# A change to a kernel

A Trainium2 kernel in raw Bass. Each change is traced through the code before it is run; then its result is given, and at the end why.

## The inputs

The reference program's inputs, by name, type and shape:

~~~text
x: float32 [2, 64, 256]
ctx_1024: float32 [2, 1024, 256]
L0_xattn_wq: float32 [1024, 256]
L0_xattn_wk: float32 [256, 256]
L0_xattn_wv: float32 [256, 256]
L0_xattn_wo: float32 [256, 1024]
L0_xattn_q_norm_w: float32 [64]
L0_xattn_k_norm_w: float32 [64]
L0_attn_input_norm_w: float32 [256]
L0_attn_a_log: float32 [256]
L0_attn_c_out: float32 [256]
L0_attn_d_skip: float32 [256]
L0_attn_ff_norm_w: float32 [256]
L0_attn_ff_fc_w: float32 [512, 256]
L0_attn_ff_proj_w: float32 [256, 512]
L0_ffn_router_w: float32 [256, 8]
L0_ffn_router_b: float32 [8]
L0_ffn_W1: float32 [8, 256, 128]
L0_ffn_b1: float32 [8, 128]
L0_ffn_W2: float32 [8, 128, 256]
L0_ffn_b2: float32 [8, 256]
L1_xattn_Wq: float32 [256, 256]
L1_xattn_bq: float32 [256]
L1_xattn_Wk: float32 [256, 256]
L1_xattn_bk: float32 [256]
L1_xattn_Wv: float32 [256, 256]
L1_xattn_bv: float32 [256]
L1_xattn_Wo: float32 [256, 256]
L1_xattn_bo: float32 [256]
L1_attn_Wq: float32 [256, 256]
L1_attn_bq: float32 [256]
L1_attn_Wk: float32 [256, 256]
L1_attn_bk: float32 [256]
L1_attn_Wv: float32 [256, 256]
L1_attn_bv: float32 [256]
L1_attn_Wo: float32 [256, 256]
L1_attn_bo: float32 [256]
L1_ffn_gate_w: float32 [256, 16]
L1_ffn_gate_b: float32 [16]
L1_ffn_shared_wg: float32 [256, 128]
L1_ffn_shared_wu: float32 [256, 128]
L1_ffn_shared_wd: float32 [128, 256]
L1_ffn_experts_wg: float32 [16, 256, 128]
L1_ffn_experts_wu: float32 [16, 256, 128]
L1_ffn_experts_wd: float32 [16, 128, 256]
~~~

## The kernel

This version passes the check below. Parts that the changes do not touch are left out, as marked.

~~~python
from contextlib import ExitStack
import numpy as np
import concourse.bass as bass
from concourse import mybir
ALU = mybir.AluOpType
ACT = mybir.ActivationFunctionType
AX = mybir.AxisListType
F32 = mybir.dt.float32
F32R = mybir.dt.float32r
U32 = mybir.dt.uint32
P = 128
B, T, D = 2, 64, 256
KT = D // P
S = 1024
NKEY = S // P
NCTX = B * NKEY
CHUNK = 512
H0, HK0, D0 = 16, 4, 64
G0 = H0 // HK0
H1, D1 = 16, 16
GRP1 = P // (2 * D1)
TILES = B * H0 // 2
FF = 512
E0, F0 = 8, 128
E1, F1 = 16, 128
LN_EPS, RMS_EPS = 1e-5, 1e-6
FAR = -1e30
ROWS = [("inw", D), ("ffw", D), ("rb", E0),
        ("bo1", D), ("abo", D), ("gb", E1)]
COLS = [("alog", KT), ("cout", KT), ("dskip", KT), ("b1", E0), ("abq", KT), ("abk", KT), ("abv", KT),
        ("bk1", KT), ("bv1", KT), ("bq1", H1 * D1 // 64),
        ("qnw", 1), ("knw", 1)]
CONSTS = [("ident", P), ("headmask", GRP1), ("pairmask", 2 * D1), ("theta0", P), ("iota", E1)]
ROOTS = ["lnA", "lnB", "rmB", "rmC", "lnC", "lnD", "lnE", "lnF"]
KEPT = ["lnA", "n2", "lnC", "lnD", "lnE", "lnF"]
TURNS = ["lnA", "normed", "scan_out", "n2", "lnC", "lnD", "lnE", "lnF"]
def nth(order, name):
    return order.index(name) + 1
def offsets(fields):
    at, out = 0, {}
    for name, n in fields:
        out[name] = (at, n)
        at += n
    return out, at
ROW_AT, NROW = offsets(ROWS)
COL_AT, NCOL = offsets(COLS)
CONST_AT, NCONST = offsets(CONSTS)
def build(nc, t):
    with ExitStack() as ctx:
        known = {}
        def sem(name):
            if name not in known:
                known[name] = nc.alloc_semaphore(name=name)
            return known[name]
        base = -(-nc.sbuf_base // 64) * 64
        top = [base]
        def region(nbytes):
            at = top[0]
            top[0] += -(-nbytes // 32) * 32
            return at
        def place(name, shape, dt, at):
            return nc.alloc_sbuf_tensor_at(name, shape, dt, offset=at)
        def new(name, shape, dt=F32):
            return place(name, shape, dt, region(4 * int(np.prod(shape[1:]))))
        r_ctx = region(4 * 2 * KT * B * S + 4 * 4 * KT * 512)
        ctx_hi = place("ctx_hi", [P, KT, B * S], F32R, r_ctx)
        ctx_lo = place("ctx_lo", [P, KT, B * S], F32R, r_ctx + 4 * KT * B * S)
        r_w = r_ctx + 8 * KT * B * S
        wkv_hi = [place(f"wkv_hi{l}", [P, KT, 512], F32R, r_w + l * 8 * KT * 512) for l in range(2)]
# ... lines 70 to 79 left out
        pt = place("pt", [P, 4, NKEY, 256], F32, r_pt)
        ctx_raw = place("ctx_raw", [P, 4, KT, CHUNK], F32, r_pt)
        wkv_raw = [place(f"wkv_raw{l}", [P, KT, 512], F32, r_pt + 4 * 4 * KT * CHUNK + l * 4 * KT * 512)
                   for l in range(2)]
        w1 = place("w1", [P, KT, E0 * F0], F32, r_pt)
# ... lines 85 to 136 left out
        banks = [ctx.enter_context(nc.psum_tensor(f"bank{i}", [P, 512], F32)) for i in range(4)]
        wide_ps = [ctx.enter_context(nc.psum_tensor(f"wide{i}", [P, 1024], F32)) for i in range(2)]
# ... lines 139 to 142 left out
        def kv_bank(i):
            return banks[i % 4]
        def turn_bank(p):
            return (bank_a, bank_b)[p % 2] if p < NCTX // 2 - 2 else banks[p % 2][:]
        def k1_piece(n):
            return n % 2, slice((n // 2) * 512, (n // 2 + 1) * 512), banks[n % 2]
        def scores(l, i):
            return wide_ps[(i + 1 - l) % 2]
        def moe_bank(n):
            return (bank_a, bank_c, bank_d, bank_b)[n]
        def inv_bank(g):
            return bank_c[:, 0:D] if g == 3 else pv_ps[g % 2][:, D:2 * D]
        def row(name):
            at, n = ROW_AT[name]
            return rows[:, at:at + n]
        def col(name, i, n=1):
            at = COL_AT[name][0] + i
            return cols[:, at:at + n]
        def const(name):
            at, n = CONST_AT[name]
            return consts[:, at:at + n]
        ident = const("ident")
        q1_sb = wide[:, 0:512].rearrange("p (b g t) -> p (b g) t", g=4, b=B)
        def q1_stack(part, x):
            return qstack[part][:].rearrange("p b (g x) t -> p (b g) x t", x=GRP1)[:, :, x]
        small = {}
        def s_(name, n=1):
            if name not in small:
                small[name] = (sum(k for _, k in small.values()), n)
                assert sum(k for _, k in small.values()) <= 400
            at, n = small[name]
            return sm[:, at:at + n]
        def then(eng, ins, name, n=1):
            ins.then_inc(sem(name), 1)
            eng.wait_ge(sem(name), n)
        block = ctx.enter_context(nc.Block())
        def loaded(eng, name):
            eng.wait_ge(sem("dma_" + name), 16)
        @block.sync
        def _(sp):
            def load(name, dst, src):
                sp.dma_start(dst, src).then_inc(sem("dma_" + name), 16)
            load("x", xs[:], t["x"])
            load("wkv0", wkv_raw[0][:], t["wkv0"])
            load("ctx0", ctx_raw[:, 0], t["ctxT"][0])
            load("consts", consts[:], t["consts"])
            load("ctx1", ctx_raw[:, 1], t["ctxT"][1])
            load("wq0", wq0[:], t["wq0"])
            load("ctx2", ctx_raw[:, 2], t["ctxT"][2])
            load("ctx3", ctx_raw[:, 3], t["ctxT"][3])
            load("cols", cols[:], t["cols"])
            load("wkv1", wkv_raw[1][:], t["wkv1"])
            load("rows", rows[:], t["rows"].partition_broadcast(P))
            load("wo0", wo0[:], t["wo0"])
            load("rw0", rw0[:], t["rw0"])
            load("b2", b2[0:E0, :], t["b2"])
            load("wq1", wq1[:], t["wq1"])
            load("wo1", wo1[:], t["wo1"])
            load("gw1", gw1[:], t["gw1"])
            sp.wait_ge(sem("pv0"), 4)
            load("fc", fc[:], t["fc"])
            load("proj", proj[:], t["proj"])
            load("w1", w1[:], t["w1"])
            load("w2", w2[:], t["w2"])
            sp.wait_ge(sem("k1_mm"), 8)
            sp.wait_ge(sem("v1_mm"), NCTX)
            load("watt", watt[:], t["watt"])
            load("wgu0", wgu[:, 0:8], t["wgu"][:, 0:8])
            load("wgu1", wgu[:, 8:17], t["wgu"][:, 8:17])
            sp.wait_ge(sem("score1"), TILES)
            load("wdn", wdn[:], t["wdn"])
            sp.wait_ge(sem("exp_sum"), E1 + 1)
            sp.dma_start(t["out"], xs[:]).then_inc(sem("stored"), 16)
            sp.wait_ge(sem("stored"), 16)
        @block.gpsimd
        def _(pool):
            pool.memset(ksq[:, :, :, D0:D0 + 1], RMS_EPS)
            pool.memset(qsq[:, :, D0:D0 + 1], RMS_EPS).then_inc(sem("eps_set"), 1)
            then(pool, pool.memset(half[:], -0.5), "half_set")
            def rsqrt(name, n=1):
                pool.wait_ge(sem("var"), nth(ROOTS, name))
                pool.tensor_tensor(s_(name + "_rs", n), s_(name + "_ve", n), half[:, 0:n],
                                   ALU.pow).then_inc(sem("root"), 1)
            def key_rsqrt(i):
                pool.wait_ge(sem("kss"), i + 1)
                if i >= 2:
                    pool.wait_ge(sem("kn0"), i - 1)
                pool.tensor_tensor(krs[:, i % 2], kss[:, i % 2], half[:, 0:4],
                                   ALU.pow).then_inc(sem("krs"), 1)
            def ctx_lo_part(hf):
                c, n = 3, CHUNK // 2
                if hf == 0:
                    pool.wait_ge(sem("ctx_hi"), c + 1)
                sl = slice(c * CHUNK + hf * n, c * CHUNK + (hf + 1) * n)
                pool.tensor_tensor(ctx_lo[:, :, sl], ctx_raw[:, c, :, hf * n:(hf + 1) * n],
                                   ctx_hi[:, :, sl].bitcast(F32), ALU.subtract).then_inc(sem("ctx_lo_pool"), 1)
            rsqrt("lnA")
            for i in range(NCTX):
                key_rsqrt(i)
                if i == 3:
                    pool.wait_ge(sem("q_var"), 1)
                if 3 <= i < 7:
                    n = i - 3
                    pool.tensor_tensor(s_("q0_rs", 16)[:, 4 * n:4 * n + 4], s_("q0_ve", 16)[:, 4 * n:4 * n + 4],
                                       half[:, 0:4], ALU.pow).then_inc(sem("q_root"), 1)
                if i in (7, 9):
                    ctx_lo_part((i - 7) // 2)
            pool.wait_ge(sem("wkv_split1"), 1)
            pool.tensor_tensor(wkv_lo[1][:], wkv_raw[1][:], wkv_hi[1][:].bitcast(F32),
                               ALU.subtract).then_inc(sem("wkv_split1"), 1)
            for name in ("lnB", "rmB", "rmC", "lnC", "lnD"):
                rsqrt(name)
            rsqrt("lnE")
            rsqrt("lnF")
        @block.tensor
        def _(pe):
            def kv_mm(i, low=None):
                c = i // 4
                if i == 0 and not low:
                    pe.wait_ge(sem("ctx_hi"), 1)
                    pe.wait_ge(sem("wkv_split0"), 2)
                if i >= 4:
                    pe.wait_ge(sem("kn0"), i - 3)
                    pe.wait_ge(sem("v0"), i - 3)
                sl = slice(i * P, (i + 1) * P)
                parts = [(ctx_hi, wkv_hi[0]), (ctx_hi, wkv_lo[0]), (ctx_lo, wkv_hi[0])]
                for n, (a, w) in enumerate(parts):
                    if low is not None and low != (n == 2):
                        continue
                    if n == 2 and i % 4 == 0 and c < 3:
                        pe.wait_ge(sem("ctx_lo_dve"), c + 1)
                    if n == 2 and i in (12, 14):
                        pe.wait_ge(sem("ctx_lo_pool"), (i - 10) // 2)
                    for k in range(KT):
                        mm = pe.matmul(kv_bank(i)[:], a[:, k, sl], w[:, k, :],
                                       start=(n == 0 and k == 0), stop=(n == 2 and k == KT - 1))
                if low is not False:
                    mm.then_inc(sem("kv_mm0"), 1)
            def k1_mm(n):
                ft, keys, bank = k1_piece(n)
                if n == 0:
                    pe.wait_ge(sem("wkv_split1"), 2)
                if n >= 2:
                    pe.wait_ge(sem("klo1"), 2 * (n - 1))
                else:
                    pe.wait_ge(sem("pv_read0"), 4)
                fs = slice(ft * P, (ft + 1) * P)
                parts = [(wkv_hi[1], ctx_hi), (wkv_lo[1], ctx_hi), (wkv_hi[1], ctx_lo)]
                for m, (w, x) in enumerate(parts):
                    for k in range(KT):
                        mm = pe.matmul(bank[:], w[:, k, fs], x[:, k, keys],
                                       start=(m == 0 and k == 0), stop=(m == 2 and k == KT - 1))
                mm.then_inc(sem("k1_mm"), 1)
            def v1_mm(*tiles):
                for i in tiles:
                    if i == 0:
                        pe.wait_ge(sem("wkv_split1"), 2)
                    if i >= 2:
                        pe.wait_ge(sem("v1"), i - 1)
                    else:
                        pe.wait_ge(sem("pt_even0"), TILES)
                        pe.wait_ge(sem("pt_odd0"), TILES)
                    parts = [(ctx_hi, wkv_hi[1]), (ctx_lo, wkv_hi[1]), (ctx_hi, wkv_lo[1])]
                    for m, (x, w) in enumerate(parts):
                        for k in range(KT):
                            mm = pe.matmul(banks[2 + i % 2][:, 0:D], x[:, k, i * P:(i + 1) * P],
                                           w[:, k, D:2 * D], start=(m == 0 and k == 0),
                                           stop=(m == 2 and k == KT - 1))
                    mm.then_inc(sem("v1_mm"), 1)
            def k_turn(p):
                pe.wait_ge(sem("kn0"), 2 * p + 2)
                if p >= NCTX // 2 - 2:
                    pe.wait_ge(sem("kn0"), NCTX - 2)
                elif p >= 2:
                    pe.wait_ge(sem("klo0"), 2 * (p - 1))
                elif p == 0:
                    pe.wait_ge(sem("kept"), nth(KEPT, "lnA"))
# ... lines 320 to 324 left out
            def turn(name, src, dst_ps):
                pe.wait_ge(sem("turn_in"), nth(TURNS, name))
                for k in range(KT):
                    mm = pe.transpose(dst_ps[:, k * P:(k + 1) * P], src[:, k * P:(k + 1) * P], ident)
                mm.then_inc(sem("turned"), 1)
            def q_turn(n):
                pe.wait_ge(sem("q_ready"), n + 1)
                if n >= 2:
                    pe.wait_ge(sem("q_lo0"), n - 1)
                dst = (bank_c, bank_d)[n % 2].rearrange("p (b h t) -> p b h t", b=B, h=4)
                for j in range(4):
                    mm = pe.transpose(dst[:, :, j, :],
                                      q_twice[:, 4 * n + j].rearrange("p x d -> p (x d)"), ident)
                mm.then_inc(sem("q_turn0"), 1)
            def score(l, i):
                b, r = divmod(i, TILES // B)
                if i == 0 and l == 0:
                    pe.wait_ge(sem("q_lo0"), 4)
                    pe.wait_ge(sem("klo0"), NKEY)
                if i == 1 and l == 0:
                    pe.wait_ge(sem("klo0"), NCTX - 4)
                if i == 8 and l == 0:
                    pe.wait_ge(sem("klo0"), NCTX)
                if i % 8 == 0 and l == 1:
                    pe.wait_ge(sem("klo1"), i + 8)
                if i < 2 and l == 1:
                    pe.wait_ge(sem("q1_lo"), 2 * i + 2)
                if i >= 2:
# ... lines 353 to 362 left out
            def p_turn(l, i):
                pe.wait_ge(sem(f"exp{l}"), i + 1)
                for hf in range(2):
                    if i >= 1:
                        pe.wait_ge(sem(f"pt_{('even', 'odd')[hf]}{l}"), i)
                    else:
                        pe.wait_ge(sem(("kn0", "v1")[l]), NCTX)
                    for j in range(4):
                        kt = 4 * hf + j
                        mm = pe.transpose(tr_ps[hf][:, j * P:(j + 1) * P],
                                          prob[:, i % 3, kt * P:(kt + 1) * P], ident)
                    mm.then_inc(sem(f"p_turn{l}"), 1)
            def inv_spread(l, g):
                pe.wait_ge(sem(f"inv_sum{l}"), g + 1)
                if g >= 2:
                    pe.wait_ge(sem(f"pv_read{l}"), g - 1)
                elif g == 0 and l == 0:
                    pe.wait_ge(sem("klo0"), NCTX)
                    pe.wait_ge(sem("v0"), NCTX)
                elif g == 0:
                    pe.wait_ge(sem("klo1"), 16)
                for j in range(4):
                    if l == 0:
                        half = slice(D0 * (j // 2), D0 * (j // 2 + 1))
                        out = inv_bank(g)[half, (j % 2) * P:(j % 2 + 1) * P]
                        inv = acc[:, D0 * j:D0 * (j + 1)]
                    else:
                        out = inv_bank(g)[32 * j:32 * j + 32, 0:P]
                        inv = acc[:, 32 * j:32 * j + 32]
                    mm = pe.matmul(out, inv, ident, start=True, stop=True)
                mm.then_inc(sem(f"inv_spread{l}"), 1)
            def pv(l, g, part):
                pe.wait_ge(sem(f"pt_even{l}"), 4 * g + 4)
                pe.wait_ge(sem(f"pt_odd{l}"), 4 * g + 4)
                b, hf = divmod(g, 2)
                for kt in range(2 * part, 2 * part + 2):
                    v = vals[:, b * NKEY + kt, :]
                    if l == 0:
                        for j in range(2):
                            mm = pe.matmul(pv_ps[g % 2][64 * j:64 * j + 64, 0:256],
                                           v[:, (2 * hf + j) * D0:(2 * hf + j + 1) * D0],
                                           pt[:, (2 * g + j) % 4, kt, :],
                                           start=(kt == 0), stop=(kt == NKEY - 1))
                    else:
                        for j in range(4):
                            f = P * hf + 32 * j
                            mm = pe.matmul(pv_ps[g % 2][32 * j:32 * j + 32, 0:P], v[:, f:f + 32],
                                           pt[:, (2 * g + j // 2) % 4, kt, (j % 2) * P:(j % 2 + 1) * P],
# ... lines 411 to 413 left out
            def attention(l):
                for i in range(TILES + 6):
                    if i < TILES and (l == 1 or i >= 2):
                        score(l, i)
                    if l == 1 and i == 1:
                        v1_mm(14, 15)
                    if 2 <= i < TILES + 2:
# ... lines 421 to 426 left out
            def linear(out, lhs, rhs, n):
                for k in range(n):
                    mm = pe.matmul(out, lhs(k), rhs(k), start=(k == 0), stop=(k == n - 1))
                return mm
            loaded(pe, "consts")
            turn("lnA", zn, bank_a)
            for low in (False, True):
                for i in range(2):
                    kv_mm(i, low)
            pe.wait_ge(sem("kept"), nth(KEPT, "lnA"))
            loaded(pe, "wq0")
            for n in range(2):
                mm = linear(W1_[:, n * 512:(n + 1) * 512], lambda k: zT[:, k, :],
                            lambda k: wq0[:, k, n * 512:(n + 1) * 512], KT)
            mm.then_inc(sem("q0_mm"), 1)
            for i in range(2, NCTX):
                kv_mm(i)
                if 12 <= i < 16:
                    q_turn(i - 12)
                if i % 2 == 0 and i >= 4:
                    k_turn((i - 4) // 2)
            k_turn(NCTX // 2 - 2)
# ... lines 449 to 451 left out
            attention(0)
            loaded(pe, "wo0")
            for k in range(8):
                if k % 4 == 0:
# ... lines 456 to 469 left out
            pe.wait_ge(sem("kept"), nth(KEPT, "n2"))
            loaded(pe, "fc")
            for j in range(FF // P):
                mm = linear((bank_b, bank_c)[j // 2][:, (j % 2) * P:(j % 2 + 1) * P],
                            lambda k: fc[:, k, j * P:(j + 1) * P], lambda k: zT[:, k, :], KT)
                if j % 2 == 1:
                    mm.then_inc(sem("ff_h"), 1)
            loaded(pe, "proj")
            for k in range(FF // P):
                if k % 2 == 0:
# ... lines 480 to 487 left out
            pe.wait_ge(sem("kept"), nth(KEPT, "lnC"))
            loaded(pe, "rw0")
            linear(bank_b[:, 0:E0], lambda k: zT[:, k, :], lambda k: rw0[:, k, :],
                   KT).then_inc(sem("router_mm"), 1)
            loaded(pe, "w1")
            for e in range(E0):
                mm = linear((bank_c, bank_d)[e // 4][:, (e % 4) * P:(e % 4 + 1) * P],
# ... lines 495 to 498 left out
            pe.transpose(bank_b[0:E0, 0:P], s_("route0", E0), ident).then_inc(sem("route_turn"), 1)
            loaded(pe, "w2")
            for n in range(E0 // 2):
                pe.wait_ge(sem("moe_act"), (2, 4, 8, 8)[n])
# ... lines 503 to 509 left out
                if n == 0:
                    pe.wait_ge(sem("routeT"), 1)
                    loaded(pe, "b2")
                    pe.matmul(bank_b[:, D:2 * D], routeT[0:E0, :], b2[0:E0, :], start=True,
                              stop=True).then_inc(sem("moe_b2"), 1)
# ... lines 515 to 520 left out
            pe.wait_ge(sem("kept"), nth(KEPT, "lnD"))
            loaded(pe, "wq1")
            for g in range(4):
                mm = linear(bank_b[:, g * P:(g + 1) * P], lambda k: wq1[:, k, g * P:(g + 1) * P],
# ... lines 525 to 529 left out
            def wvo_mm(k):
                linear(bank_d[:, k * D:(k + 1) * D], lambda m: watt[:, 2, m, k * P:(k + 1) * P],
                       lambda m: watt[:, 3, m, :], KT).then_inc(sem("wvo_mm"), 1)
            loaded(pe, "wo1")
            loaded(pe, "watt")
            for k in range(KT):
                if k == 1:
# ... lines 537 to 565 left out
            pe.wait_ge(sem("kept"), nth(KEPT, "lnF"))
            loaded(pe, "gw1")
            linear(bank_b[:, 0:E1], lambda k: zT[:, k, :], lambda k: gw1[:, k, :],
                   KT).then_inc(sem("gate_mm"), 1)
            for n in range(E1 + 3):
                if n <= E1:
                    loaded(pe, "wgu0" if n < 8 else "wgu1")
                    if n >= 2:
                        pe.wait_ge(sem("exp_h"), n - 1)
# ... lines 575 to 579 left out
                if n >= 2:
                    m = n - 2
                    if m == 0:
                        loaded(pe, "wdn")
                    pe.wait_ge(sem("exp_h"), m + 1)
                    if m >= 2:
# ... lines 586 to 589 left out
        def _(act):
            def v_copy(i):
                act.wait_ge(sem("kv_mm0"), i + 1)
                if i >= 2:
                    act.wait_ge(sem("kss"), i - 1)
                if i == 0:
                    act.wait_ge(sem("eps_set"), 1)
                act.activation(ksq[:, i % 2, :, 0:D0], kv_bank(i)[:, 0:D].rearrange("p (h d) -> p h d", h=HK0),
                               ACT.Square, scale=D0 ** -0.5).then_inc(sem("ksq"), 1)
                act.activation(vals[:, i], kv_bank(i)[:, D:2 * D], ACT.Copy).then_inc(sem("v0"), 1)
            def k_hi(m):
                p, half = divmod(m, 2)
                act.wait_ge(sem("k_turn0"), p + 1)
                rows_ = slice(64 * half, 64 * half + 64)
                act.activation(kstack[rows_, half::2, 2 * p * P:(2 * p + 2) * P],
                               turn_bank(p)[rows_, :].rearrange("p (h k) -> p h k", h=2),
                               ACT.Copy).then_inc(sem("khi0"), 1)
            def k1_hi(n):
                ft, keys, bank = k1_piece(n)
                act.wait_ge(sem("k1_mm"), n + 1)
                for half in range(2):
                    rows_ = slice(64 * half, 64 * half + 64)
                    act.activation(kstack[rows_, 2 * ft + half, keys], bank[rows_, :], ACT.Identity,
                                   bias=cols[rows_, COL_AT["bk1"][0] + ft:COL_AT["bk1"][0] + ft + 1]
                                   ).then_inc(sem("khi1"), 1)
            def v1_copy(*tiles):
                for i in tiles:
                    act.wait_ge(sem("v1_mm"), i + 1)
                    if i == 0:
                        act.wait_ge(sem("pv0"), 4)
                    act.activation(vals[:, i, :], banks[2 + i % 2][:, 0:D], ACT.Copy).then_inc(sem("v1"), 1)
            def q_hi(n):
                act.wait_ge(sem("q_turn0"), n + 1)
                if n == 0:
                    act.wait_ge(sem("qk_w"), 1)
                act.activation(qstack[0][:, :, 4 * n:4 * n + 4, :],
                               (bank_c, bank_d)[n % 2].rearrange("p (b h t) -> p b h t", b=B, h=4),
                               ACT.Copy, scale=s_("qk_w")).then_inc(sem("q_hi0"), 1)
            def ctx_hi_part(c):
                loaded(act, f"ctx{c}")
                act.activation(ctx_hi[:, :, c * CHUNK:(c + 1) * CHUNK], ctx_raw[:, c],
                               ACT.Copy).then_inc(sem("ctx_hi"), 1)
            def exp(l, i):
                act.wait_ge(sem(f"nmx{l}"), i + 1)
                if i >= 3:
                    act.wait_ge(sem(f"p_turn{l}"), 2 * (i - 2))
                act.activation(prob[:, i % 3], scores(l, i)[:], ACT.Exp, bias=nmx[:, l, i:i + 1],
                               accum_out=sums[:, l, i:i + 1]).then_inc(sem(f"exp{l}"), 1)
            def pt_even(l, i):
                act.wait_ge(sem(f"p_turn{l}"), 2 * i + 1)
                if l == 0 and i == 4:
                    act.wait_ge(sem("wkv_split1"), 2)
                if i >= 8 and i % 4 == 0:
                    act.wait_ge(sem(f"pv{l}"), i // 4 - 1)
                act.activation(pt[:, (i // 2) % 4, 0:4, (i % 2) * P:(i % 2 + 1) * P],
                               tr_ps[0][:].rearrange("p (k q) -> p k q", k=4),
                               ACT.Copy).then_inc(sem(f"pt_even{l}"), 1)
            def attention(l):
                for i in range(TILES + 2):
                    if i >= 2:
                        pt_even(l, i - 2)
                    if i < TILES:
                        exp(l, i)
                    if l == 1 and i == 0:
                        v1_copy(13, 14)
                    if l == 1 and i == 1:
                        v1_copy(15)
            loaded(act, "wkv0")
            act.activation(wkv_hi[0][:], wkv_raw[0][:], ACT.Copy).then_inc(sem("wkv_split0"), 1)
            ctx_hi_part(0)
            ctx_hi_part(1)
            for i in range(NCTX):
                v_copy(i)
                if i >= 5:
                    k_hi(i - 5)
                if i == 1:
                    ctx_hi_part(2)
                    act.wait_ge(sem("q0_mm"), 1)
                    act.activation(qsq[:, :, 0:D0], W1_[:].rearrange("p (h d) -> p h d", h=H0), ACT.Square,
                                   scale=D0 ** -0.5).then_inc(sem("q_sq"), 1)
                if i == 3:
                    ctx_hi_part(3)
                if i == 7:
                    loaded(act, "wkv1")
                    act.activation(wkv_hi[1][:], wkv_raw[1][:], ACT.Copy).then_inc(sem("wkv_split1"), 1)
                if i == 9:
                    loaded(act, "cols")
                    then(act, act.activation(s_("ea", KT), cols[:, 0:KT], ACT.Exp), "decay")
                    act.activation(s_("decay", KT), s_("ea", KT), ACT.Exp,
                                   scale=-1.0).then_inc(sem("decay"), 1)
                if 12 <= i < 16:
                    q_hi(i - 12)
            for m in range(NCTX - 5, NCTX):
                k_hi(m)
            attention(0)
            v1_copy(0, 1)
            k1_hi(0)
            k1_hi(1)
            v1_copy(2, 3, 4, 5, 6)
            k1_hi(2)
            v1_copy(7)
            for n in range(2):
                act.wait_ge(sem("ff_h"), n + 1)
                act.activation(wide[:, n * D:(n + 1) * D], (bank_b, bank_c)[n][:, 0:D], ACT.Tanh,
                               scale=0.5).then_inc(sem("ff_tanh"), 1)
            k1_hi(3)
            k1_hi(4)
            v1_copy(8)
            act.wait_ge(sem("r_nmax"), 1)
            act.activation(s_("r_exp", E0), s_("r_logit", E0), ACT.Exp, bias=s_("r_nmax"),
                           accum_out=s_("r_sum")).then_inc(sem("r_exp"), 1)
            for e in range(E0):
                act.wait_ge(sem("moe_h"), e // 4 + 1)
                act.activation(wide[:, e * P:(e + 1) * P], (bank_c, bank_d)[e // 4][:, (e % 4) * P:(e % 4 + 1) * P],
# ... lines 704 to 709 left out
            for x in range(GRP1):
                act.activation(q1_stack(0, x), q1_sb, ACT.Copy,
                               scale=const("headmask")[:, x:x + 1]).then_inc(sem("q1_hi"), 1)
            k1_hi(7)
            attention(1)
            act.wait_ge(sem("wvo_mm"), 2)
            act.activation(wvo[:].rearrange("p k n -> p (k n)"), bank_d, ACT.Copy).then_inc(sem("wvo_sb"), 1)
            act.wait_ge(sem("att_v"), 1)
            act.activation(att_v, bank_d[:, 0:D], ACT.Copy).then_inc(sem("att_v_sb"), 1)
            act.wait_ge(sem("att_s"), 1)
            for n, (func, scale) in enumerate(((ACT.Relu, 1.0), (ACT.Tanh, 0.5), (ACT.Tanh, 1.0))):
# ... lines 721 to 734 left out
        def _(dve):
            count = [0]
            def link(ins):
                count[0] += 1
                ins.then_inc(sem("dve_link"), 1)
                dve.wait_ge(sem("dve_link"), count[0])
            def layer_norm(name, src, meanwhile=None):
                link(dve.bn_stats(s_("bn", 6), src))
                link(dve.bn_aggr(s_(name + "_mv", 2), s_("bn", 6)))
                dve.tensor_scalar(s_(name + "_ve"), s_(name + "_mv", 2)[:, 1:2], LN_EPS, None,
                                  ALU.add).then_inc(sem("var"), 1)
                if meanwhile is not None:
                    meanwhile()
                dve.wait_ge(sem("root"), nth(ROOTS, name))
                ins = dve.tensor_scalar(zn[:], src, s_(name + "_mv", 2)[:, 0:1], s_(name + "_rs"),
                                        ALU.subtract, ALU.mult)
                if name == "lnB":
                    link(ins)
                else:
                    then(dve, ins, "turn_in", nth(TURNS, name))
            def rms(name, src, out, weight, meanwhile=None):
                dve.tensor_tensor_reduce(scratch[:], src, src, 1.0 / D, RMS_EPS, ALU.mult, ALU.add,
                                         s_(name + "_ve")).then_inc(sem("var"), 1)
                if meanwhile is not None:
                    meanwhile()
                dve.wait_ge(sem("root"), nth(ROOTS, name))
                return dve.scalar_tensor_tensor(out, src, s_(name + "_rs"), weight, ALU.mult, ALU.mult)
            def keep_turned(name, ps):
                dve.wait_ge(sem("turned"), nth(TURNS, name))
                dve.tensor_copy(zT[:].rearrange("p k n -> p (k n)"), ps[:, 0:2 * P]
                                ).then_inc(sem("kept"), 1)
            def low(lo, src, hi, name):
                dve.tensor_tensor(lo, src, hi.bitcast(F32), ALU.subtract).then_inc(sem(name), 1)
            def key_squares(i):
                dve.wait_ge(sem("ksq"), i + 1)
                if i >= 2:
                    dve.wait_ge(sem("krs"), i - 1)
                dve.tensor_reduce(kss[:, i % 2], ksq[:, i % 2], AX.X, ALU.add).then_inc(sem("kss"), 1)
            def key_scale(i):
                dve.wait_ge(sem("krs"), i + 1)
                dve.wait_ge(sem("v0"), i + 1)
                if i >= 4:
                    dve.wait_ge(sem("k_turn0"), (i - 2) // 2)
                dve.tensor_tensor(kn[:, i % 4].rearrange("p (h d) -> p h d", h=4),
                                  kv_bank(i)[:, 0:D].rearrange("p (h d) -> p h d", h=4),
                                  krs[:, i % 2].unsqueeze(2).to_broadcast([P, 4, D0]),
                                  ALU.mult).then_inc(sem("kn0"), 1)
            def k_lo(m):
                p, half = divmod(m, 2)
                dve.wait_ge(sem("khi0"), 2 * p + 2)
                rows_, other = slice(64 * half, 64 * half + 64), slice(64 - 64 * half, 128 - 64 * half)
                keys = slice(2 * p * P, (2 * p + 2) * P)
                dve.tensor_tensor(kstack[other, half::2, keys],
                                  turn_bank(p)[rows_, :].rearrange("p (h k) -> p h k", h=2),
                                  kstack[rows_, half::2, keys].bitcast(F32),
                                  ALU.subtract).then_inc(sem("klo0"), 1)
            def q_lo(n):
                dve.wait_ge(sem("q_hi0"), n + 1)
                out = qstack[1][:, :, 4 * n:4 * n + 4, :].rearrange("p b h t -> p b (h t)")
                dve.scalar_tensor_tensor(out, (bank_c, bank_d)[n % 2].rearrange("p (b n) -> p b n", b=B),
                                         s_("qk_w"),
                                         qstack[0][:, :, 4 * n:4 * n + 4, :].bitcast(F32).rearrange(
                                             "p b h t -> p b (h t)"),
                                         ALU.mult, ALU.subtract).then_inc(sem("q_lo0"), 1)
            def k1_lo(n):
                n, half = divmod(n, 2)
                ft, keys, bank = k1_piece(n)
                dve.wait_ge(sem("khi1"), 2 * n + 1 + half)
                if half == 0:
                    dve.wait_ge(sem("khi1"), 2 * n + 2)
                rows_, other = slice(64 * half, 64 * half + 64), slice(64 - 64 * half, 128 - 64 * half)
                dve.scalar_tensor_tensor(kstack[other, 2 * ft + half, keys], bank[rows_, :],
                                         cols[rows_, COL_AT["bk1"][0] + ft:COL_AT["bk1"][0] + ft + 1],
                                         kstack[rows_, 2 * ft + half, keys].bitcast(F32),
                                         ALU.add, ALU.subtract).then_inc(sem("klo1"), 1)
            def row_max(l, i):
                dve.wait_ge(sem(f"score{l}"), i + 1)
                dve.tensor_reduce(nmx[:, l, i:i + 1], scores(l, i)[:], AX.X, ALU.max,
                                  negate=True).then_inc(sem(f"nmx{l}"), 1)
            def inv_sum(l, g):
# ... lines 815 to 818 left out
                if l == 0:
                    ins = dve.tensor_copy(acc[:].rearrange("p (j d) -> p j d", j=4),
                                          rsum[:].unsqueeze(2).to_broadcast([P, 4, D0]))
                else:
                    ins = dve.tensor_tensor(acc[:, 0:P].rearrange("p (j d) -> p j d", j=4),
                                            rsum[:].unsqueeze(2).to_broadcast([P, 4, 2 * D1]),
# ... lines 825 to 827 left out
            def pt_odd(l, i):
                dve.wait_ge(sem(f"p_turn{l}"), 2 * i + 2)
                if l == 0 and i == 4:
                    dve.wait_ge(sem("wkv_split1"), 2)
                if i >= 8 and i % 4 == 0:
                    dve.wait_ge(sem(f"pv{l}"), i // 4 - 1)
                dve.tensor_copy(pt[:, (i // 2) % 4, 4:8, (i % 2) * P:(i % 2 + 1) * P],
                                tr_ps[1][:].rearrange("p (k q) -> p k q", k=4)
                                ).then_inc(sem(f"pt_odd{l}"), 1)
            def inv_read(l, g):
                dve.wait_ge(sem("inv_spread%d" % l if g == 3 else "pv%d" % l), g + 1)
                if g >= 1:
                    dve.wait_ge(sem(f"pv_read{l}"), g)
                n = (D, P)[l]
                then(dve, dve.tensor_copy(inv_all[:, 0:n], inv_bank(g)[:, 0:n]), "inv_all", 4 * l + g + 1)
            def pv_read(l, g):
                if g != 3:
                    inv_read(l, g)
                dve.wait_ge(sem(f"pv{l}"), g + 1)
                b, hf = divmod(g, 2)
                if l == 0:
                    dve.tensor_tensor(oT[:, 4 * hf:4 * hf + 4, b, :],
                                      pv_ps[g % 2][:, 0:256].rearrange("p (g t) -> p g t", g=4),
                                      inv_all[:].rearrange("p (g t) -> p g t", g=4),
                                      ALU.mult).then_inc(sem("pv_read0"), 1)
                else:
                    link(dve.tensor_tensor(scratch[:, 0:P], pv_ps[g % 2][:, 0:P], inv_all[:, 0:P], ALU.mult))
                    then(dve, dve.scalar_tensor_tensor(oT[:, hf, b, :], scratch[:, 0:T], col("bv1", hf),
                                                       scratch[:, T:2 * T], ALU.add, ALU.add),
                         "pv_read1", g + 1)
            def attention(l):
                for i in range(TILES + 7):
                    if i < TILES and (l == 1 or i >= 2):
                        row_max(l, i)
                    if l == 1 and i == 1:
                        k1_lo(14)
                        k1_lo(15)
                        dve.tensor_tensor(x_bias[:], xs[:], row("bo1"), ALU.add).then_inc(sem("x_bias0"), 1)
                    if 2 <= i < TILES + 2:
                        pt_odd(l, i - 2)
                    if i >= 5 and i % 4 == 1 and i < TILES + 4:
                        inv_sum(l, (i - 5) // 4)
                    if i >= 10 and i % 4 == 2:
                        pv_read(l, (i - 10) // 4)
                    if i == TILES + 3:
                        inv_read(l, 3)
            def route(name, values, n, factor, meanwhile=None):
                top, idx, w = s_(name + "_top", 8), s_(name + "_idx", 8), s_(name + "_w", 2)
                link(dve.max(top, values))
                link(dve.max_index(idx.bitcast(U32), top, values))
                link(dve.tensor_copy(s_(name + "_at", 2), idx[:, 0:2].bitcast(U32)))
                link(dve.tensor_tensor(s_(name + "_s"), top[:, 0:1], top[:, 1:2], ALU.add))
                link(dve.reciprocal(s_(name + "_r"), s_(name + "_s")))
                if meanwhile is not None:
                    meanwhile()
                link(dve.tensor_scalar(w, top[:, 0:2], s_(name + "_r"), factor, ALU.mult, ALU.mult))
                at = s_(name + "_at", 2)
                link(dve.tensor_scalar(s_(name + "_a", n), const("iota")[:, 0:n], at[:, 0:1], w[:, 0:1],
                                       ALU.is_equal, ALU.mult))
                link(dve.tensor_scalar(s_(name + "_b", n), const("iota")[:, 0:n], at[:, 1:2], w[:, 1:2],
                                       ALU.is_equal, ALU.mult))
                then(dve, dve.tensor_tensor(s_(name, n), s_(name + "_a", n), s_(name + "_b", n), ALU.add), name)
            loaded(dve, "x")
            layer_norm("lnA", xs[:])
            dve.wait_ge(sem("wkv_split0"), 1)
            low(wkv_lo[0][:], wkv_raw[0][:], wkv_hi[0][:], "wkv_split0")
            def ctx_lo_chunk(c):
                dve.wait_ge(sem("ctx_hi"), c + 1)
                sl = slice(c * CHUNK, (c + 1) * CHUNK)
                low(ctx_lo[:, :, sl], ctx_raw[:, c], ctx_hi[:, :, sl], "ctx_lo_dve")
            ctx_lo_chunk(0)
            keep_turned("lnA", bank_a)
            ctx_lo_chunk(1)
            for i in range(NCTX + 6):
                if 2 <= i < NCTX + 2:
                    key_scale(i - 2)
                if i < NCTX:
                    key_squares(i)
                if i == 1:
                    ctx_lo_chunk(2)
                if i == 3:
                    dve.wait_ge(sem("q_sq"), 1)
                    dve.tensor_reduce(s_("q0_ve", 16), qsq, AX.X, ALU.add).then_inc(sem("q_var"), 1)
                if i == 6:
                    loaded(dve, "cols")
                    dve.tensor_tensor(s_("qk_w"), col("qnw", 0), col("knw", 0), ALU.mult).then_inc(sem("qk_w"), 1)
                if 8 <= i < 12:
                    n = i - 8
                    hs = slice(4 * n, 4 * n + 4)
                    dve.wait_ge(sem("q_root"), n + 1)
                    dve.tensor_tensor(q_twice[:, hs],
                                      W1_[:, 256 * n:256 * (n + 1)].rearrange(
                                          "p (h d) -> p h d", h=4).unsqueeze(2).to_broadcast([P, 4, 2, D0]),
                                      s_("q0_rs", 16)[:, hs].unsqueeze(2).unsqueeze(3).to_broadcast(
                                          [P, 4, 2, D0]), ALU.mult).then_inc(sem("q_ready"), 1)
                if i in (NCTX + 2, NCTX + 4):
                    row_max(0, (i - NCTX - 2) // 2)
                if 13 <= i < 17:
                    q_lo(i - 13)
                if i >= 6:
                    k_lo(i - 6)
            attention(0)
            dve.wait_ge(sem("decay"), 2)
            link(dve.tensor_copy(decays[:].rearrange("p k b t -> p k (b t)"),
                                 s_("decay", KT).unsqueeze(2).to_broadcast([P, KT, B * T])))
            dve.memset(decays[:].rearrange("p k b t -> p (k b) t")[:, :, 0:1], 0.0).then_inc(sem("decays"), 1)
            dve.tensor_copy(bv_wide[:], col("abv", 0, KT).unsqueeze(2).to_broadcast([P, KT, P])
                            ).then_inc(sem("bv_wide"), 1)
            dve.wait_ge(sem("out0_mm"), 1)
            link(dve.tensor_tensor(xs[:], xs[:], bank_a[:, 0:D], ALU.add))
            layer_norm("lnB", xs[:])
            rms("rmB", zn[:], normed, row("inw")).then_inc(sem("turn_in"), 1)
            k1_lo(0)
            dve.wait_ge(sem("turned"), nth(TURNS, "normed"))
# ... lines 942 to 944 left out
            for k in range(KT):
                ks = slice(k * P, (k + 1) * P)
                dve.tensor_scalar(skip[:, ks], bank_c[:, ks], col("dskip", k), None,
                                  ALU.mult).then_inc(sem("skip"), 1)
            dve.wait_ge(sem("scan"), 1)
            dve.wait_ge(sem("skip"), 2)
            for k in range(KT):
                ks = slice(k * P, (k + 1) * P)
                ins = dve.scalar_tensor_tensor(scan_out[:, ks], scan[:, ks], col("cout", k), skip[:, ks],
                                               ALU.mult, ALU.add)
# ... lines 955 to 990 left out
            for n in range(E0 // 2):
# ... lines 992 to 996 left out
                if n == 0:
                    ins = dve.tensor_scalar(scratch[:], out, w, None, ALU.mult)
                else:
                    ins = dve.scalar_tensor_tensor(scratch[:], out, w, scratch[:], ALU.mult, ALU.add)
                ins.then_inc(sem("moe_acc"), 1)
# ... lines 1002 to 1033 left out
            for n, w in enumerate((0.1, 0.1, 0.15)):
                dve.wait_ge(sem("att_parts"), n + 1)
                link(dve.scalar_tensor_tensor(att_theta, att_parts[:, n, :], w,
                                              const("theta0") if n == 0 else att_theta, ALU.mult, ALU.add))
            dve.tensor_reduce(s_("att_nmax"), att_theta, AX.X, ALU.max,
                              negate=True).then_inc(sem("att_nmax"), 1)
# ... lines 1040 to 1053 left out
            def hidden(n):
                dve.wait_ge(sem("exp_tanh"), n + 1)
                link(dve.scalar_tensor_tensor(hid[:, n % 2, 0, :], hid[:, n % 2, 0, :], 1.0,
                                              banks[n % 2][:, 0:P], ALU.add, ALU.mult))
                if n >= 2:
                    dve.wait_ge(sem("exp_dn"), n - 1)
                dve.tensor_tensor(hid[:, n % 2, 1, :], hid[:, n % 2, 0, :], banks[n % 2][:, P:2 * P],
                                  ALU.mult).then_inc(sem("exp_h"), 1)
            route("route1", s_("g_sig", E1), E1, 0.5, lambda: hidden(0))
            r1 = s_("route1", E1)
            for n in range(1, E1 + 3):
                if n <= E1:
                    hidden(n)
                if n >= 2:
                    m = n - 2
                    dve.wait_ge(sem("exp_dn"), m + 1)
                    w = 0.5 if m == 0 else r1[:, m - 1:m]
                    then(dve, dve.scalar_tensor_tensor((xs if m == E1 else acc)[:], banks[2 + m % 2][:, 0:D],
                                                       w, acc[:], ALU.mult, ALU.add), "exp_sum", m + 1)
def kernel(**inputs):
# ... lines 1074 to 1076 left out
    def by_rows(w):
        return w.reshape(-1, P, w.shape[-1]).transpose(1, 0, 2)
    L0, L1, A = "L0_xattn_", "L1_xattn_", "L1_attn_"
    ctxT = a["ctx_1024"].reshape(B * S, D).T.reshape(KT, P, 4, CHUNK).transpose(2, 1, 0, 3)
    wo0 = a[L0 + "wo"].T.reshape(2, 2, G0, D0, D).transpose(0, 2, 1, 3, 4).reshape(H0 * D0, D)
    eye = np.eye(P, dtype=np.float32)
    p = np.arange(P)
    consts = {
# ... lines 1085 to 1088 left out
        "iota": np.tile(np.arange(E1), (P, 1)),
# ... lines 1090 to 1097 left out
    cols = {"alog": on_p(a["L0_attn_a_log"]), "cout": on_p(a["L0_attn_c_out"]),
            "dskip": on_p(a["L0_attn_d_skip"]), "b1": a["L0_ffn_b1"].T, "abq": on_p(a[A + "bq"]),
            "abk": on_p(a[A + "bk"]), "abv": on_p(a[A + "bv"]), "bk1": on_p(a[L1 + "bk"]), "bv1": on_p(a[L1 + "bv"]),
            "bq1": np.tile(a[L1 + "bq"].reshape(-1, 64).T, (2, 1)),
            "qnw": np.tile(a[L0 + "q_norm_w"], 2)[:, None], "knw": np.tile(a[L0 + "k_norm_w"], 2)[:, None]}
    arrays = {
        "x": a["x"].reshape(B * T, D),
        "ctxT": ctxT,
        "wkv0": by_rows(np.concatenate([a[L0 + "wk"], a[L0 + "wv"]]).T),
        "wkv1": by_rows(np.concatenate([a[L1 + "Wk"], a[L1 + "Wv"]]).T),
# ... lines 1108 to 1115 left out
        "wq1": by_rows(np.tile(a[L1 + "Wq"].T.reshape(D, 4, 1, 64), (1, 1, 2, 1)).reshape(D, 2 * D)),
# ... lines 1117 to 1128 left out
    for name, v in arrays.items():
        fed["in_" + name] = np.ascontiguousarray(v)
        t[name] = nc.dram_tensor("in_" + name, fed["in_" + name].shape, F32, kind="ExternalInput").ap()
    t["out"] = nc.dram_tensor("out", (B * T, D), F32, kind="ExternalOutput").ap()
# ... lines 1133 to 1136 left out
~~~

## The check

Each version is built for the chip and then run in the instruction-level simulator with its race detector on. The run must end, and the outputs must be finite and agree with the reference within bounds. A version can fail by a data race, a semaphore race, a deadlock, NaN or inf, wrong values, a read of memory that it has not written, or a refusal by the build. The simulator fills memory that was never written with NaN and refuses most reads of bytes that still belong to an earlier tile. The race detector takes semaphore waits and drains, with what follows from them, as order. Queue order serves between TensorE's matmuls and transposes, except in the row-tile case below; on another engine it does not order a compute instruction's write after an earlier compute instruction's read, whatever the distance. It also counts as data races, when nothing orders them, two engines on one PSUM bank and 32-partition quadrant, reads included; two matmuls from different row tiles of one tiling mode into one bank and quadrant; and two Pool instructions in which different Q7 cores both read or both write the same 16 partitions, the cores being counted from each operand's start partition. A wait on an engine's compute instruction covers its earlier compute instructions. Most reads of SBUF or PSUM bytes last written under another tensor's name are refused, padding included.

## Change 1, to the kernel above

~~~diff
--- before.py
+++ after.py
@@ -184,7 +184,9 @@
                 sp.dma_start(dst, src).then_inc(sem("dma_" + name), 16)
             load("x", xs[:], t["x"])
             load("wkv0", wkv_raw[0][:], t["wkv0"])
-            load("ctx0", ctx_raw[:, 0], t["ctxT"][0])
+            for hf in range(2):
+                half_c = slice(hf * CHUNK // 2, (hf + 1) * CHUNK // 2)
+                load(f"ctx0_{hf}", ctx_raw[:, 0, :, half_c], t["ctxT"][0][:, :, half_c])
             load("consts", consts[:], t["consts"])
             load("ctx1", ctx_raw[:, 1], t["ctxT"][1])
             load("wq0", wq0[:], t["wq0"])
@@ -229,14 +231,14 @@
                     pool.wait_ge(sem("kn0"), i - 1)
                 pool.tensor_tensor(krs[:, i % 2], kss[:, i % 2], half[:, 0:4],
                                    ALU.pow).then_inc(sem("krs"), 1)
-            def ctx_lo_part(hf):
-                c, n = 3, CHUNK // 2
-                if hf == 0:
-                    pool.wait_ge(sem("ctx_hi"), c + 1)
+            def ctx_lo_part(c, hf):
+                n = CHUNK // 2
+                pool.wait_ge(sem("ctx_hi"), 2 if c == 0 else c + 2)
                 sl = slice(c * CHUNK + hf * n, c * CHUNK + (hf + 1) * n)
                 pool.tensor_tensor(ctx_lo[:, :, sl], ctx_raw[:, c, :, hf * n:(hf + 1) * n],
                                    ctx_hi[:, :, sl].bitcast(F32), ALU.subtract).then_inc(sem("ctx_lo_pool"), 1)
             rsqrt("lnA")
+            ctx_lo_part(0, 1)
             for i in range(NCTX):
                 key_rsqrt(i)
                 if i == 3:
@@ -246,7 +248,7 @@
                     pool.tensor_tensor(s_("q0_rs", 16)[:, 4 * n:4 * n + 4], s_("q0_ve", 16)[:, 4 * n:4 * n + 4],
                                        half[:, 0:4], ALU.pow).then_inc(sem("q_root"), 1)
                 if i in (7, 9):
-                    ctx_lo_part((i - 7) // 2)
+                    ctx_lo_part(3, (i - 7) // 2)
             pool.wait_ge(sem("wkv_split1"), 1)
             pool.tensor_tensor(wkv_lo[1][:], wkv_raw[1][:], wkv_hi[1][:].bitcast(F32),
                                ALU.subtract).then_inc(sem("wkv_split1"), 1)
@@ -260,7 +262,7 @@
                 c = i // 4
                 if i == 0 and not low:
                     pe.wait_ge(sem("ctx_hi"), 1)
-                    pe.wait_ge(sem("wkv_split0"), 2)
+                    pe.wait_ge(sem("wkv_split0"), 1)
                 if i >= 4:
                     pe.wait_ge(sem("kn0"), i - 3)
                     pe.wait_ge(sem("v0"), i - 3)
@@ -269,10 +271,12 @@
                 for n, (a, w) in enumerate(parts):
                     if low is not None and low != (n == 2):
                         continue
+                    if n == 1 and i == 0:
+                        pe.wait_ge(sem("wkv_split0"), 2)
                     if n == 2 and i % 4 == 0 and c < 3:
                         pe.wait_ge(sem("ctx_lo_dve"), c + 1)
-                    if n == 2 and i in (12, 14):
-                        pe.wait_ge(sem("ctx_lo_pool"), (i - 10) // 2)
+                    if n == 2 and i in (2, 12, 14):
+                        pe.wait_ge(sem("ctx_lo_pool"), {2: 1, 12: 2, 14: 3}[i])
                     for k in range(KT):
                         mm = pe.matmul(kv_bank(i)[:], a[:, k, sl], w[:, k, :],
                                        start=(n == 0 and k == 0), stop=(n == 2 and k == KT - 1))
@@ -656,7 +660,11 @@
                         v1_copy(15)
             loaded(act, "wkv0")
             act.activation(wkv_hi[0][:], wkv_raw[0][:], ACT.Copy).then_inc(sem("wkv_split0"), 1)
-            ctx_hi_part(0)
+            for hf in range(2):
+                half_c = slice(hf * CHUNK // 2, (hf + 1) * CHUNK // 2)
+                loaded(act, f"ctx0_{hf}")
+                act.activation(ctx_hi[:, :, half_c], ctx_raw[:, 0, :, half_c],
+                               ACT.Copy).then_inc(sem("ctx_hi"), 1)
             ctx_hi_part(1)
             for i in range(NCTX):
                 v_copy(i)
@@ -892,9 +900,10 @@
             dve.wait_ge(sem("wkv_split0"), 1)
             low(wkv_lo[0][:], wkv_raw[0][:], wkv_hi[0][:], "wkv_split0")
             def ctx_lo_chunk(c):
-                dve.wait_ge(sem("ctx_hi"), c + 1)
-                sl = slice(c * CHUNK, (c + 1) * CHUNK)
-                low(ctx_lo[:, :, sl], ctx_raw[:, c], ctx_hi[:, :, sl], "ctx_lo_dve")
+                n = CHUNK // 2 if c == 0 else CHUNK
+                dve.wait_ge(sem("ctx_hi"), 1 if c == 0 else c + 2)
+                sl = slice(c * CHUNK, c * CHUNK + n)
+                low(ctx_lo[:, :, sl], ctx_raw[:, c, :, 0:n], ctx_hi[:, :, sl], "ctx_lo_dve")
             ctx_lo_chunk(0)
             keep_turned("lnA", bank_a)
             ctx_lo_chunk(1)
~~~

### Trace

1. The hunks, in order.
 - Sync: `load("ctx0", ...)` becomes two loads of keys 0:256 and 256:512, on `dma_ctx0_0` and `dma_ctx0_1`.
 - Pool helper: `ctx_lo_part(c, hf)` now waits `ctx_hi` for 2 when c is 0, otherwise c + 2, on both halves.
 - Pool: a new `ctx_lo_part(0, 1)` sits after `rsqrt("lnA")`; the later calls pass c = 3.
 - PE: the first wait on `wkv_split0` drops to 1, and the wait for 2 moves to n == 1 of i == 0.
 - PE: the `ctx_lo_pool` waits become 1 at i = 2, 2 at i = 12, and 3 at i = 14.
 - ACT: `ctx_hi_part(0)` becomes two half copies, each incrementing `ctx_hi`.
 - DVE: `ctx_lo_chunk(0)` covers keys 0:256 only and waits for 1; chunks 1 and 2 wait for c + 2.

2. Loads. The destination `ctx_raw[:, 0, :, half_c]` is [128, 2, 256], and the source `t["ctxT"][0][:, :, half_c]` is [128, 2, 256]. Each load has its own semaphore reaching 16. `dma_ctx0` has no waiter left, since `ctx_hi_part` is now called only for c = 1, 2 and 3. The two destinations are disjoint, and nothing else writes them this early.

3. `ctx_hi` counts. ACT increments run: keys 0:256 gives 1, keys 256:512 gives 2, chunk 1 gives 3, chunk 2 gives 4, chunk 3 gives 5. DVE waits 1, 3 and 4 for chunks 0, 1 and 2. Pool waits 2 for the half of chunk 0 and 5 for chunk 3. All these counts match the data that those engines read. All increments come from ACT in queue order, so no rival increment can meet a wait.

4. `ctx_lo_pool` counts. Pool produces 1 for keys 256:512, 2 for keys 1536:1792, and 3 for keys 1792:2048. For i = 2 and 3 the low part needs the first: i = 2 waits for 1, and i = 3 follows on PE. For i = 12 and 13 the need is 2; for i = 14 and 15 it is 3. The waits agree. The low parts of i = 0 and 1 use keys 0:256, which DVE writes before `ctx_lo_dve` 1.

5. `wkv_split0`. Can the value 1 be reached by something other than the high copy? ACT increments after `wkv_hi[0]`; DVE's `low(...)` waits for 1 before its own increment. So 1 means the high weights, and 2 also means the low weights. In `kv_mm(0, False)`, n = 0 reads `wkv_hi[0]`, and the inserted wait for 2 precedes n = 1 reading `wkv_lo[0]`. That wait is reached because `low=False` skips only n = 2. The split closes.

6. Could Pool's earlier blocking wait form a cycle? `ctx_lo_part(0, 1)` needs `ctx_hi` 2, which ACT reaches before `v_copy(0)` and with only `dma_wkv0` and the two ctx0 loads behind it. `rsqrt("lnA")` has already incremented `root`, so DVE's layer norm is not held. Key roots come later. No cycle appears.

7. Does the new Pool read of `ctx_raw` get overwritten by `pt`? One `pt` slot is 8 × 256 × 4 = 8192 bytes, so slot 0 lies over ctx_raw chunks 0 and 1. The first `pt` write waits `p_turn0`, which follows `exp0`, `nmx0`, the scores, `klo0`, `kn0`, and then `krs` incremented by Pool after this instruction. A wait on Pool's later instruction covers the earlier one. The operands are SBUF only, 128 partitions, same dtypes as the existing Pool subtraction, so Pool is legal here.

8. Now the high part of each matmul. `ctx_hi` is read by PE at n = 0 and n = 1, before any low wait. The only PE wait naming `ctx_hi` is

 `if i == 0 and not low: pe.wait_ge(sem("ctx_hi"), 1)`.

 Previously one increment covered keys 0:512, thus i = 0 to 3. Now it covers 0:256, thus i = 0 and 1. `kv_mm(2)` has `sl` = 256:384, written by the second ACT half copy, whose increment is `ctx_hi` 2.

9. Is that copy ordered before `kv_mm(2)` by another wait? PE has run these waits by then:
 - `dma_consts` and `turn_in` 1. The latter comes from DVE after `root` 1, which Pool raises before its wait for `ctx_hi` 2.
 - `ctx_hi` 1, `wkv_split0` 1 and 2. The second is DVE's, after only ACT's first copy.
 - `ctx_lo_dve` 1, in the low pass of i = 0. DVE waited only for `ctx_hi` 1 there.
 - `kept` 1. `keep_turned("lnA", bank_a)` follows `ctx_lo_chunk(0)` and waits `turned`; `ctx_lo_chunk(1)`, which waits for 3, comes after it.
 - `dma_wq0`. It was issued after ctx0_1, but the Trainium skill's DMA page states that completion is not FIFO per issuing engine, and the ACT copy is a further step anyhow.

 None carries ACT's second copy. In `kv_mm(2)` itself, `i >= 4` is false, the n == 1 wait belongs to i == 0, and `ctx_lo_pool` 1 is taken at n == 2, after four matmuls (n = 0 and 1, k = 0 and 1) have been issued against keys 256:384.

10. Neighbouring trips. `kv_mm(3)` comes after PE's wait for `ctx_lo_pool` 1, and Pool had waited for `ctx_hi` 2, so keys 384:512 are ordered. `kv_mm(4)` waits `v0` 1; `v_copy(0)` follows `ctx_hi_part(1)` on ACT, so chunk 1 is covered. At i = 8, `v0` 5 comes from `v_copy(4)`, after chunk 2 and chunk 3 were written at i = 1 and i = 3. Only the trip i = 2 is exposed.

11. Weighing. The counts, the Pool operand, the weight split and the region reuse all close. What stays open is an ACT write of `ctx_hi[:, :, 256:512]` against PE reads of `ctx_hi[:, k, 256:384]`, with no semaphore path between them. Timing may well place the write first, since the query matmuls intervene, so stale or NaN values are only possible. The missing order is there on every schedule, and a detector that counts waits as order should report it. The forecast is a data race at `kv_mm(2)`.

Verdict before the run: it fails with a data race (chance of passing: 4 in 100).

### Result

The version failed with a data race.

~~~text
RaceCondition: Single-core race (core 0)
READ(ctx_hi_49) without proper synchronization with prior op WRITE(ctx_hi_49) which is Activation instruction #3, but this READ is only synchronized with Activation instructions through #2.
Prior Instruction I-1723 : ACT Activation wait:S[dma_ctx0_1]>=16 out=[dt.float32r@ctx_hi_49_set+256:[[4096, 128], [2048, 2], [1, 256]]] in=[dt.float32@ctx_raw_62_set+256:[[4096, 128], [512, 2], [1, 256]], 0, 1, 0] func=ActivationFunctionType.Copy  update:S[ctx_hi]++1
Current Instruction I-256 :  PE Matmult out=[dt.float32@bank2_set:[[512, 128], [1, 512]]] in=[dt.float32r@wkv_hi0_51_set:[[1024, 128], [1, 512]], dt.float32r@ctx_hi_49_set+256:[[4096, 128], [1, 128]]] start_tensor_calc=True stop_tensor_calc=False tile_size=(128, 128) tile_position=(0, 0) 
~~~

## Trying a fix

Steps 8 and 9 found this fault. I-256 is the `kv_mm(2)` matmul into `bank2`, reading `ctx_hi` from offset 256; I-1723, Activation instruction #3, is the second half copy, and PE is synchronized only through #2. A repair must make PE wait for `ctx_hi` 2 before that read.

~~~diff
--- before.py
+++ after.py
@@ -264,4 +264,6 @@
                     pe.wait_ge(sem("ctx_hi"), 1)
                     pe.wait_ge(sem("wkv_split0"), 1)
+                if i == 2:
+                    pe.wait_ge(sem("ctx_hi"), 2)
                 if i >= 4:
                     pe.wait_ge(sem("kn0"), i - 3)
~~~

The wait stands before the first matmul of `kv_mm(2)`, so both high parts over keys 256:384 follow the second half copy, and `kv_mm(3)` follows in PE order. The count 2 comes from ACT before `v_copy(0)`, needing only loads, so no cycle arises. Later ACT increments keep the order of the first two. The remaining risk is a second fault hidden by the first, such as in the new Pool subtraction; its counts and regions appear closed. Chance of passing: 92 in 100.

The patched version passed the check.

The run confirms that the one wait removes the reported race and that no second fault stood behind it in this check; the patched version was not run on a chip. The patch cures the fault and gives up no half-chunk split. The words "must make PE wait for `ctx_hi` 2" before the patch are too strict: by the code, `ctx_lo_pool` 1, taken before n = 0 of `kv_mm(2)`, would carry the same order, since Pool waited for `ctx_hi` 2 before that increment. That variant was not run.

## Why change 1 failed

The deciding rule is in the Trainium skill's architecture overview: engines run in parallel and synchronize only through semaphores. Before the change one copy of keys 0:512 stood behind `ctx_hi` 1, which covered i = 0 to 3. A chip is exposed too: if ACT's second half copy comes late, PE multiplies old bytes. How often that would happen is not run.

The trace in hindsight. The forecast was right, and by the real cause: steps 8 and 9 decide the case, and both hold.

Recounted: `ctx_hi` ends at 5, `ctx_lo_pool` at 3, and a `pt` slot is 8192 bytes against 4096 per `ctx_raw` chunk.

The patched version leaves the new Pool part, the split `wkv_split0` wait and the counts untouched, which settles for this check that they are sound. Step 11's "stale or NaN values" are not run.

To carry over. When one producer copy is split into parts with an increment each, list every consumer trip by the range it reads and check that a wait that carries that part's write, directly or through another engine's semaphore, precedes its first read. A wait placed only for a later operand, such as the low part, comes too late for the reads before it, though it can cover later trips, as it does for `kv_mm(3)`.
